# Attention stage: value bias folded into the output bias, value evacuation moved from the vector engine to the scalar engine, and one slot of the spare-bank schedule reordered

A Trainium2 kernel in raw Bass, reviewed for correctness before it was run.

## The reference

~~~python
import numpy as np
import jax
import jax.numpy as jnp
def _softmax(x, axis=-1):
    return jax.nn.softmax(x, axis=axis)
def _gelu(x):
    return jax.nn.gelu(x, approximate=True)
def _silu(x):
    return jax.nn.silu(x)
def _sigmoid(x):
    return jax.nn.sigmoid(x)
def _layernorm(x, axis=-1, eps=1e-05):
    m = jnp.mean(x, axis=axis, keepdims=True)
    v = jnp.var(x, axis=axis, keepdims=True)
    return (x - m) / jnp.sqrt(v + eps)
def _scatter_add(tgt, idx, src, axis=0):
    return tgt.at[idx].add(src)
def _segment_sum(src, seg, n):
    return jax.ops.segment_sum(src, seg, n)
kernel_name = 'mk_decoder_postln_d1_seqx_r8_3428fa'
def setup_inputs(seed: int=0):
    np.random.seed(seed)
    _w = jnp.asarray
    def _rec_inputs():
        import jax
        import jax.numpy as jnp
        _rk = jax.random.key(seed)
        x = -0.0005207 + 1.001 * jax.random.normal(jax.random.fold_in(_rk, 1), (128, 64, 128), jnp.float32)
        _lenS = 64 - jax.random.randint(jax.random.fold_in(_rk, 7), (128,), 0, max(1, 64 // 4) + 1, jnp.int32)
        _lenS2 = 64 - jax.random.randint(jax.random.fold_in(_rk, 8), (128,), 0, max(1, 64 // 4) + 1, jnp.int32)
        _ctx_512P = jax.random.normal(jax.random.fold_in(_rk, 11), (128, 16, 64), jnp.float32)
        _ctx_512c = jax.random.dirichlet(jax.random.fold_in(_rk, 511), 0.3 * jnp.ones((16,), jnp.float32), (128, 64))
        _ctx_512t = jnp.einsum('bsk,bkd->bsd', _ctx_512c, _ctx_512P)
        _ctx_512t = _ctx_512t * jax.lax.rsqrt(jnp.mean(jnp.square(_ctx_512t)) + 1e-12) * 0.953939
        ctx_512 = 0.502058 + 0.29099 * (_ctx_512t + 0.3 * jax.random.normal(jax.random.fold_in(_rk, 611), (128, 64, 64), jnp.float32))
        itok_BxS2xS_0_7 = jax.random.randint(jax.random.fold_in(_rk, 12), (128, 64, 64), 0, 8, jnp.int32)
        return (x, ctx_512, itok_BxS2xS_0_7)
    x, ctx_512, itok_BxS2xS_0_7 = _rec_inputs()
    def _L0_attn_setup():
        import jax, jax.numpy as jnp
        import numpy as np
        import math
        D_MODEL = 128
        N_HEADS = 16
        HEAD_DIM = D_MODEL // N_HEADS
        FACTOR = 5
        B, L = (4, 512)
        key = jax.random.key(seed)
        ks = jax.random.split(key, 10)
        s = 1.0 / math.sqrt(D_MODEL)
        U = min(FACTOR * int(math.ceil(math.log(L))), L)
        return {'x': jax.random.normal(ks[0], (B, L, D_MODEL), dtype=jnp.float32), 'Wq': jax.random.normal(ks[1], (D_MODEL, D_MODEL), dtype=jnp.float32) * s, 'bq': jnp.zeros((D_MODEL,), jnp.float32), 'Wk': jax.random.normal(ks[2], (D_MODEL, D_MODEL), dtype=jnp.float32) * s, 'bk': jnp.zeros((D_MODEL,), jnp.float32), 'Wv': jax.random.normal(ks[3], (D_MODEL, D_MODEL), dtype=jnp.float32) * s, 'bv': jnp.zeros((D_MODEL,), jnp.float32), 'Wo': jax.random.normal(ks[4], (D_MODEL, D_MODEL), dtype=jnp.float32) * s, 'bo': jnp.zeros((D_MODEL,), jnp.float32), 'sample_idx': jax.random.permutation(ks[5], L)[:U].astype(jnp.int32)}
    _L0_attn_all = _L0_attn_setup()
    _L0_attn_in = {k: v for k, v in _L0_attn_all.items() if k in ('Wq', 'bq', 'Wk', 'bk', 'Wv', 'bv', 'Wo', 'bo', 'sample_idx')}
    del _L0_attn_all
    def _L0_xattn_setup():
        import jax, jax.numpy as jnp
        import numpy as np
        key = jax.random.key(seed)
        k1, k2, k3, k4, k5 = jax.random.split(key, 5)
        B, K, S, E, I, D = (4, 2, 64, 8, 128, 256)
        x = jax.random.normal(k1, (B, S, I), dtype=jnp.float32)
        weights = jax.random.uniform(k2, (B, K, S), dtype=jnp.float32)
        ensembles = jax.random.randint(k3, (B, K, S), 0, E, dtype=jnp.int64)
        lim1 = float(np.sqrt(6.0 / (D + I)))
        proj_in = jax.random.uniform(k4, (E, D, I), dtype=jnp.float32, minval=-lim1, maxval=lim1)
        proj_out = jax.random.uniform(k5, (E, I, D), dtype=jnp.float32, minval=-lim1, maxval=lim1)
        return {'x': x, 'weights': weights, 'ensembles': ensembles, 'proj_in': proj_in, 'proj_out': proj_out}
    _L0_xattn_all = _L0_xattn_setup()
    _L0_xattn_in = {k: v for k, v in _L0_xattn_all.items() if k in ('proj_in', 'proj_out')}
    del _L0_xattn_all
    def _L0_ffn_setup():
        import jax, jax.numpy as jnp
        import numpy as np
        B, S, D = (2, 256, 128)
        E, K, F = (16, 2, 64)
        FS = 128
        key = jax.random.key(seed)
        ks = jax.random.split(key, 8)
        def w(k, shape, fan_in):
            return jax.random.normal(k, shape, jnp.float32) / np.sqrt(fan_in).astype(np.float32)
        return {'x': jax.random.normal(ks[0], (B, S, D), jnp.float32), 'Wr': w(ks[1], (D, E), D), 'Wg': w(ks[2], (E, D, F), D), 'Wu': w(ks[3], (E, D, F), D), 'Wd': w(ks[4], (E, F, D), F), 'Sg': w(ks[5], (D, FS), D), 'Su': w(ks[6], (D, FS), D), 'Sd': w(ks[7], (FS, D), FS)}
    _L0_ffn_all = _L0_ffn_setup()
    _L0_ffn_in = {k: v for k, v in _L0_ffn_all.items() if k in ('Wr', 'Wg', 'Wu', 'Wd', 'Sg', 'Su', 'Sd')}
    del _L0_ffn_all
    return {'x': x, 'ctx_512': ctx_512, 'itok_BxS2xS_0_7': itok_BxS2xS_0_7, 'L0_attn_Wq': _L0_attn_in['Wq'], 'L0_attn_bq': _L0_attn_in['bq'], 'L0_attn_Wk': _L0_attn_in['Wk'], 'L0_attn_bk': _L0_attn_in['bk'], 'L0_attn_Wv': _L0_attn_in['Wv'], 'L0_attn_bv': _L0_attn_in['bv'], 'L0_attn_Wo': _L0_attn_in['Wo'], 'L0_attn_bo': _L0_attn_in['bo'], 'L0_attn_sample_idx': _L0_attn_in['sample_idx'], 'L0_xattn_proj_in': _L0_xattn_in['proj_in'], 'L0_xattn_proj_out': _L0_xattn_in['proj_out'], 'L0_ffn_Wr': _L0_ffn_in['Wr'], 'L0_ffn_Wg': _L0_ffn_in['Wg'], 'L0_ffn_Wu': _L0_ffn_in['Wu'], 'L0_ffn_Wd': _L0_ffn_in['Wd'], 'L0_ffn_Sg': _L0_ffn_in['Sg'], 'L0_ffn_Su': _L0_ffn_in['Su'], 'L0_ffn_Sd': _L0_ffn_in['Sd']}
def reference(x, ctx_512, itok_BxS2xS_0_7, L0_attn_Wq, L0_attn_bq, L0_attn_Wk, L0_attn_bk, L0_attn_Wv, L0_attn_bv, L0_attn_Wo, L0_attn_bo, L0_attn_sample_idx, L0_xattn_proj_in, L0_xattn_proj_out, L0_ffn_Wr, L0_ffn_Wg, L0_ffn_Wu, L0_ffn_Wd, L0_ffn_Sg, L0_ffn_Su, L0_ffn_Sd):
    import jax
    import jax.numpy as jnp
    def _L0_attn_ref(x, Wq, bq, Wk, bk, Wv, bv, Wo, bo, sample_idx):
        import jax, jax.numpy as jnp
        import numpy as np
        import math
        D_MODEL = 128
        N_HEADS = 16
        HEAD_DIM = D_MODEL // N_HEADS
        FACTOR = 5
        B, L = (4, 512)
        Bv, Lv, _ = x.shape
        scale = HEAD_DIM ** (-0.5)
        U = min(FACTOR * int(math.ceil(math.log(Lv))), Lv)
        def proj(W, b):
            y = jnp.einsum('bld,de->ble', x, W) + b
            return y.reshape(Bv, Lv, N_HEADS, HEAD_DIM).transpose(0, 2, 1, 3)
        Q = proj(Wq, bq)
        K = proj(Wk, bk)
        V = proj(Wv, bv)
        K_sample = K[:, :, sample_idx, :]
        QK_s = jnp.einsum('bhld,bhsd->bhls', Q, K_sample) * scale
        M = QK_s.max(axis=-1) - QK_s.mean(axis=-1)
        _, top_idx = jax.lax.top_k(M, U)
        Q_red = jnp.take_along_axis(Q, top_idx[..., None], axis=2)
        scores = jnp.einsum('bhud,bhld->bhul', Q_red, K) * scale
        attn = jax.nn.softmax(scores, axis=-1)
        out_red = jnp.einsum('bhul,bhld->bhud', attn, V)
        out = jnp.broadcast_to(V.mean(axis=2, keepdims=True), (Bv, N_HEADS, Lv, HEAD_DIM))
        bi = jnp.arange(Bv)[:, None, None]
        hi = jnp.arange(N_HEADS)[None, :, None]
        out = out.at[bi, hi, top_idx].set(out_red)
        out = out.transpose(0, 2, 1, 3).reshape(Bv, Lv, D_MODEL)
        return jnp.einsum('bld,de->ble', out, Wo) + bo
    def _L0_xattn_ref(x, weights, ensembles, proj_in, proj_out):
        import jax, jax.numpy as jnp
        import numpy as np
        E = proj_in.shape[0]
        h = jax.nn.relu(jnp.einsum('edi,bsi->bsed', proj_in, x))
        o = jnp.einsum('eid,bsed->bsei', proj_out, h)
        onehot = jax.nn.one_hot(ensembles, E, dtype=x.dtype)
        gate = jnp.einsum('bks,bkse->bse', weights, onehot)
        return jnp.einsum('bsei,bse->bsi', o, gate)
    def _L0_ffn_ref(x, Wr, Wg, Wu, Wd, Sg, Su, Sd):
        import jax, jax.numpy as jnp
        import numpy as np
        B, S, D = (2, 256, 128)
        E, K, F = (16, 2, 64)
        FS = 128
        b, s, d = x.shape
        T = b * s
        xf = x.reshape(T, d)
        shared = jax.nn.silu(xf @ Sg) * (xf @ Su) @ Sd
        probs = jax.nn.softmax(xf @ Wr, axis=-1)
        topk_p, topk_i = jax.lax.top_k(probs, K)
        n_exp = Wr.shape[1]
        cw = jnp.zeros((T, n_exp), x.dtype).at[jnp.arange(T)[:, None], topk_i].add(topk_p)
        def step(acc, ew):
            wg, wu, wd, c = ew
            y = jax.nn.silu(xf @ wg) * (xf @ wu) @ wd
            return (acc + y * c[:, None], None)
        routed, _ = jax.lax.scan(step, jnp.zeros_like(xf), (Wg, Wu, Wd, cw.T))
        return (routed + shared).reshape(b, s, d)
    x = _layernorm(x + _L0_attn_ref(x, L0_attn_Wq, L0_attn_bq, L0_attn_Wk, L0_attn_bk, L0_attn_Wv, L0_attn_bv, L0_attn_Wo, L0_attn_bo, L0_attn_sample_idx), axis=-1)
    x = _layernorm(x + _L0_xattn_ref(x, ctx_512, itok_BxS2xS_0_7, L0_xattn_proj_in, L0_xattn_proj_out), axis=-1)
    x = _layernorm(x + _L0_ffn_ref(x, L0_ffn_Wr, L0_ffn_Wg, L0_ffn_Wu, L0_ffn_Wd, L0_ffn_Sg, L0_ffn_Su, L0_ffn_Sd), axis=-1)
    return x
_drawn_inputs = setup_inputs
def setup_inputs(seed=0):
    import zlib
    import numpy as np
    out = dict(_drawn_inputs(seed))
    spreads = {'L0_attn_bq': (0.0, 0.1),
     'L0_attn_bk': (0.0, 0.1),
     'L0_attn_bv': (0.0, 0.1),
     'L0_attn_bo': (0.0, 0.1)}
    factors = {}
    for name, (base, spread) in spreads.items():
        noise = np.random.default_rng([zlib.crc32(name.encode()), seed]).standard_normal(out[name].shape)
        drawn = base * np.exp(spread * noise) if base else spread * noise
        out[name] = jnp.asarray(drawn.astype(out[name].dtype))
    for name, factor in factors.items():
        out[name] = (out[name] * factor).astype(out[name].dtype)
    return out
~~~

## The kernel before

This version passed the check below.

Parts that the change does not touch are left out, as marked.

~~~python
from contextlib import ExitStack
import concourse.bass as bass
from concourse import mybir
F32 = mybir.dt.float32
F32R = mybir.dt.float32r
F16 = mybir.dt.float16
BF16 = mybir.dt.bfloat16
I32 = mybir.dt.int32
U32 = mybir.dt.uint32
ALU = mybir.AluOpType
ACT = mybir.ActivationFunctionType
X_AXIS = mybir.AxisListType.X
P = 128
B = 128
L = 64
D = 128
H = 16
HD = D // H
NS = 35
NTOP = 25
TC = 4
BC = 2 * TC
CW = TC * P
NCH = B // BC
UNITS = 2 * TC
KW = L + NS + 2
SW = L + NS + 1
SCALE = float(HD) ** -0.5
BIG = 3.0e38
EPS = 1e-5
# ... lines 31 to 40 left out
    def settle(self):
        self.engine.wait_ge(self.semaphore, self.n)
    def restart(self):
        self.settle()
        self.engine.sem_clear(self.semaphore)
        self.n = 0
SLOTS = [
    ["A xT", "F mT", "A xS"],
    ["A q", "A k0"],
    ["A v", "A k1"],
    ["A sq0", "A sq1", "F sel"],
    ["A sq2", "A sq3", "A sk00", "A sk01"],
    ["F aT", "A sk10", "A sk11", "F y"],
    ["A sk20", "A sk21", "A vm"],
    ["A sk30", "A sk31", "F x1T"],
]
class Plan:
    def __init__(self, slots):
        self.slots = slots
        every = [n for s in slots for n in s]
        self.items = {"A": [n for n in every if n[0] == "A"], "F": [n for n in every if n[0] == "F"], "AF": every}
        assert len(every) % 2 == 0
    def at(self, c, name):
        a, f, af = (self.items[i] for i in ("A", "F", "AF"))
        if isinstance(c, int) and c <= 0:
# ... lines 66 to 74 left out
ATTENTION = Plan(SLOTS)
# ... lines 76 to 86 left out
def attention(nc, k, x, wq, bq, wk, bk, wv, bv, wo, bo, sample_idx):
    with ExitStack() as ctx:
        def sb(name, shape, dt=F32):
            return ctx.enter_context(nc.sbuf_tensor(name, shape, dt))
        def ps(name, shape, dt=F32):
            return ctx.enter_context(nc.psum_tensor(name, shape, dt))
        def sem(name):
            return ctx.enter_context(nc.semaphore(name))
        X, XTh, XTl, ident = k.X, k.XTh, k.XTl, k.ident
        Wq, Wk, Wv, Wo = (sb(n, [P, D]) for n in ("Wq", "Wk", "Wv", "Wo"))
        Wqs = sb("Wqs", [P, D])
        bqc, bkc, bqs = sb("bqc", [P, 1]), sb("bkc", [P, 1]), sb("bqs", [P, 1])
        bvf = sb("bvf", [P, D])
        bvh = sb("bvh", [P, H // 2, HD])
        bof = sb("bof", [P, D])
        idx = sb("idx", [P, NS], I32)
        idf, neg = sb("idf", [P, NS]), sb("neg", [P, NS])
        lrow = sb("lrow", [P, 1], I32)
        lrowf = sb("lrowf", [P, 1])
        hot, cnt = sb("hot", [P, NS]), sb("cnt", [P, 1])
        SELW = NS + 2
        selbd = sb("selbd", [P, 2, SELW])
        rep = sb("rep", [P, 4, 4, P], F16)
        xin = sb("xin", [P, 2, TC, D])
        xb = sb("xb", [P, 2, TC, D])
        xT = sb("xT", [P, BC, KW])
        qhi, qlo = sb("qhi", [P, BC, L], F16), sb("qlo", [P, BC, L], F16)
        khi, klo = sb("khi", [P, BC, KW], F16), sb("klo", [P, BC, KW], F16)
        QS = sb("QS", [P, 2, 4, BC, L], F16)
        KS = sb("KS", [P, 2, 4, BC, SW], F16)
        VB = sb("VB", [P, 2, BC, H // 2, 2 * (HD + 1)])
        att = sb("att", [P, 2, TC, D])
        nmax, smax = sb("nmax", [P, 2, 8]), sb("smax", [P, 2, 8])
        PR = sb("PR", [P, 2, 8, L])
        PT = sb("PT", [P, 2, 4, P])
        M = sb("M", [P, 2, TC * H])
        ROUNDS = (NTOP + 7) // 8
        NSENT = 8 * ROUNDS - NTOP
# ... lines 125 to 128 left out
        selT = sb("selT", [P, TC * H])
        O9 = sb("O9", [P, 2, TC, H, HD + 1])
        rden = sb("rden", [P, TC, H])
        onorm = sb("onorm", [P, TC, H, HD])
        attT = sb("attT", [P, CW])
        y = sb("y", [P, TC, D])
        stats, mv = sb("stats", [P, TC, 6]), sb("mv", [P, TC, 2])
        vare, rstd = sb("vare", [P, TC, 1]), sb("rstd", [P, TC, 1])
        nmean, shift = sb("nmean", [P, TC, 1]), sb("shift", [P, TC, 1])
        x1s, x1T = sb("x1s", [P, TC, D]), sb("x1T", [P, CW])
        psS = [ps(f"psS{i}", [P, 2, 512]) for i in range(2)]
        psP = ps("psP", [P, 4, P])
        psO = ps("psO", [P, H * (HD + 1)])
        spare = [ps(f"spare{i}", [P, 512]) for i in range(2)]
        loaded = sem("weights_loaded")
        consts = sem("constants_made")
        folded = sem("constants_folded")
        x_loaded = [sem(f"x_loaded{i}") for i in range(2)]
        xb_made = sem("x_plus_bias_made")
        filled = [sem(f"spare{i}_filled") for i in range(2)]
        emptied = [sem(f"spare{i}_emptied") for i in range(2)]
        hi_made = sem("high_parts_made")
        scored = sem("scores_filled")
        scores_read = sem("scores_read")
        shifted = sem("scores_shifted")
        probs = sem("probabilities_made")
        turned = sem("probabilities_turned")
        turned_kept = sem("turned_probabilities_in_sbuf")
        weighed = sem("values_weighed")
        out_read = sem("output_tile_read")
        chosen_made = sem("choice_made")
        mixed = sem("heads_mixed")
        var_made = sem("variance_made")
        rstd_made = sem("rstd_made")
        x1_made = sem("x1_made")
        x1_kept = sem("x1_kept")
        shift_made = sem("shift_made")
        hi_kept, lo_kept = sem("x1_high_part_kept"), sem("x1_low_part_kept")
        own_v = sem("vector_results")
        block = ctx.enter_context(nc.Block())
        @block.sync
        def _(sp):
            for dst, src in ((Wq, wq), (Wk, wk), (Wv, wv), (Wo, wo)):
                sp.dma_start(dst[:], src).then_inc(loaded, 16)
            sp.dma_start(bqc[:], bq.rearrange("(e a) -> e a", a=1)).then_inc(loaded, 16)
            sp.dma_start(bkc[:], bk.rearrange("(e a) -> e a", a=1)).then_inc(loaded, 16)
            sp.dma_start(bvf[:], bv.partition_broadcast(P)).then_inc(loaded, 16)
            sp.dma_start(bof[:], bo.partition_broadcast(P)).then_inc(loaded, 16)
            sp.dma_start(idx[:], sample_idx.partition_broadcast(P)).then_inc(loaded, 16)
            def load(c, par):
                for b2 in range(2):
                    src = x[bass.ds(BC * c, BC)].rearrange("(t b) l d -> b l t d", b=2)
                    sp.dma_start(xin[L * b2:L * b2 + L, par], src[b2]).then_inc(x_loaded[par], 16)
            load(0, 0)
            load(1, 1)
            with sp.Fori(0, (NCH - 2) // 2) as pair:
                sp.wait_ge(xb_made, 2 * pair + 1)
                load(2 * pair + 2, 0)
                sp.wait_ge(xb_made, 2 * pair + 2)
                load(2 * pair + 3, 1)
        @block.gpsimd
        def _(pool):
# ... lines 191 to 195 left out
            pool.memset(selbd[:], 0.0).then_inc(consts, 1)
            pool.memset(VB[:], 0.0).then_inc(consts, 1)
            pool.memset(top0[:], BIG).then_inc(consts, 1)
            pool.memset(rstd[:], 0.0).then_inc(x1_kept, 1)
            pool.wait_ge(consts, 6)
            for half in range(2):
                pool.memset(VB[L * half:L * half + L, :, :, :, (HD + 1) * half + HD], 1.0).then_inc(consts, 1)
                pool.wait_ge(consts, 7 + half)
            for kind, (k0, k1) in enumerate(((0, 1), (2, 3), (0, 2), (1, 3))):
                for t in range(4):
# ... lines 206 to 209 left out
            def body(c, par, scores, prepare, finish):
# ... lines 211 to 216 left out
                    pool.wait_ge(x1_made, c)
                    pool.tensor_copy(X[:, bass.ds((c - 1) * TC, TC), :], x1s[:]).then_inc(x1_kept, 1)
                    pool.wait_ge(hi_kept, c)
                    chunk = bass.ds((c - 1) * CW, CW)
                    pool.tensor_tensor(XTl[:, chunk], x1T[:], XTh[:, chunk].bitcast(F32), ALU.subtract
                                       ).then_inc(lo_kept, 1)
                if prepare:
                    pool.wait_ge(x_loaded[n], loads_of(c + 1, n))
                    b, m = spare_bank(c, "A xS")
                    pool.wait_ge(emptied[b], m)
                    bias = bof[:].rearrange("p (a d) -> p a d", a=1).to_broadcast([P, TC, D])
                    pool.tensor_tensor(xb[:, n], xin[:, n], bias, ALU.add).then_inc(xb_made, 1)
            pool.wait_ge(loaded, 16 * 9)
            run_bodies(pool, body)
            pool.wait_ge(x1_kept, NCH + 1)
            pool.wait_ge(lo_kept, NCH)
        @block.tensor
        def _(pe):
            pe.wait_ge(consts, 24)
            pe.wait_ge(folded, 10)
            pe.wait_ge(loaded, 16 * 9)
            def body(c, par, scores, prepare, finish):
                nxt = prv = 1 - par
                def item(name):
                    b, n = spare_bank(c, name)
                    bank = spare[b]
                    wait(pe, emptied[b], n - 1)
                    def kept(earlier):
                        b2, n2 = spare_bank(c, earlier)
                        if b2 != b:
                            pe.wait_ge(emptied[b2], n2)
                    if name == "A xT":
                        pe.wait_ge(x_loaded[nxt], loads_of(c + 1, nxt))
                        for t in range(TC):
                            last = pe.transpose(bank[:, P * t:P * t + P], xin[:, nxt, t], ident[:])
                    elif name == "A xS":
                        for t in range(TC):
                            last = pe.matmul(bank[:, 2 * SELW * t:2 * SELW * (t + 1)], xin[:, nxt, t],
                                             selbd[:].rearrange("p b s -> p (b s)"), start=True, stop=True)
                    elif name == "A q":
# ... lines 257 to 308 left out
                def score(u):
                    t, jp = u // 2, u % 2
                    if u == 0:
                        if isinstance(c, int) and c == 0:
                            for name in ("A sk30", "A sk31"):
                                b, n = spare_bank(-1, name)
                                pe.wait_ge(emptied[b], n)
                        else:
                            pe.wait_ge(probs, UNITS * c)
# ... lines 318 to 334 left out
                def weigh(u):
# ... lines 336 to 340 left out
                    for q in range(4):
                        for b2 in range(2):
                            last = pe.matmul(
                                psO[L * b2:L * b2 + L, 18 * (4 * jp + q):18 * (4 * jp + q + 1)],
                                PT[:, v % 2, q, L * b2:L * b2 + L], VB[:, vp, 2 * t + b2, 4 * jp + q, :],
                                start=True, stop=True)
                    last.then_inc(weighed, 1)
# ... lines 348 to 350 left out
                    if (scores and u >= 1) or (u == 0 and finish):
                        turn(u)
                    names = ATTENTION.now(u, prepare, finish)
                    for name in names[:2]:
                        item(name)
                    if (scores and u >= 2) or (u < 2 and finish):
                        weigh(u)
                    for name in names[2:]:
                        item(name)
            run_bodies(pe, body)
        @block.scalar
        def _(act):
            act.wait_ge(folded, 10)
            act.wait_ge(loaded, 16 * 9)
            def body(c, par, scores, prepare, finish):
                nxt = 1 - par
                def item(name):
                    if name in ("A v", "A vm", "F mT", "F sel", "F y"):
                        return
                    b, n = spare_bank(c, name)
                    bank = spare[b]
                    act.wait_ge(filled[b], n)
                    if name == "A xT":
                        act.copy(xT[:, :, 0:L], bank[:].rearrange("p (b l) -> p b l", l=L)).then_inc(emptied[b], 1)
                    elif name == "A xS":
                        act.copy(xT[:, :, L:KW], bank[:, 0:BC * SELW].rearrange("p (b s) -> p b s", s=SELW)
                                 ).then_inc(emptied[b], 1)
                    elif name == "A q":
                        act.activation(qhi[:], bank[:].rearrange("p (b l) -> p b l", l=L), ACT.Identity,
                                       bias=bqs[:, 0:1]).then_inc(hi_made, 1)
                    elif name in ("A k0", "A k1"):
                        h = int(name[-1])
                        act.activation(khi[:, 4 * h:4 * h + 4], bank[:, 0:4 * KW].rearrange("p (b s) -> p b s", s=KW),
                                       ACT.Identity, bias=bkc[:, 0:1]).then_inc(hi_made, 1)
                    elif name[:4] == "A sq":
                        act.copy(QS[:, nxt, int(name[4])], bank[:].rearrange("p (b l) -> p b l", l=L)
                                 ).then_inc(emptied[b], 1)
                    elif name[:4] == "A sk":
                        t, h = int(name[4]), int(name[5])
                        act.copy(KS[:, nxt, t, 4 * h:4 * h + 4], bank[:, 0:4 * SW].rearrange("p (b s) -> p b s", s=SW)
                                 ).then_inc(emptied[b], 1)
                    elif name == "F aT":
                        act.copy(attT[:], bank[:]).then_inc(emptied[b], 1)
                    elif name == "F x1T":
                        act.copy(x1T[:], bank[:]).then_inc(emptied[b], 1)
                        act.wait_ge(emptied[b], n)
                        act.copy(XTh[:, bass.ds((c - 1) * CW, CW)], x1T[:]).then_inc(hi_kept, 1)
                for u in range(UNITS):
                    g = UNITS * c + u
                    if (scores and u >= 1) or (u == 0 and finish):
                        act.wait_ge(turned, g)
                        wait(act, weighed, g - 2)
                        act.copy(PT[:, (u - 1) % 2], psP[:]).then_inc(turned_kept, 1)
                    names = ATTENTION.now(u, prepare, finish)
                    for name in names:
# ... lines 406 to 416 left out
                        last.then_inc(x1_made, 1)
                    if "F x1T" in names:
                        item("F x1T")
            run_bodies(act, body)
        @block.vector
        def _(dve):
            own = Own(dve, own_v)
            tt, ts, stt = dve.tensor_tensor, dve.tensor_scalar, dve.scalar_tensor_tensor
            dve.wait_ge(loaded, 16 * 9)
            dve.wait_ge(consts, 24)
            ts(Wqs[:], Wq[:], SCALE, None, ALU.mult).then_inc(folded, 1)
            ts(bqs[:], bqc[:], SCALE, None, ALU.mult).then_inc(folded, 1)
            bvp = bvf[:].rearrange("p (a b d) -> p a b d", b=2, d=HD)
            for half in range(2):
                dve.tensor_copy(bvh[L * half:L * half + L], bvp[L * half:L * half + L, :, half, :]).then_inc(folded, 1)
            own.add(dve.tensor_copy(idf[:], idx[:]))
            own.add(dve.tensor_copy(lrowf[:], lrow[:]))
            own.settle()
            own.add(ts(neg[:], idf[:], 0.0, float(L), ALU.is_lt, ALU.mult))
            own.settle()
            own.add(tt(idf[:], idf[:], neg[:], ALU.add))
            own.settle()
            own.add(ts(idf[:], idf[:], 0.0, float(L - 1), ALU.max, ALU.min))
            own.settle()
            own.add(ts(hot[:], idf[:], lrowf[:, 0:1], None, ALU.is_equal))
            own.settle()
            own.add(dve.reduce_sum(cnt[:], hot[:], axis=X_AXIS))
            own.settle()
            for half in range(2):
                rows = slice(L * half, L * half + L)
                dve.tensor_copy(selbd[rows, half, 0:NS], hot[rows]).then_inc(folded, 1)
                ts(selbd[rows, half, NS:NS + 1], cnt[rows], 1.0 / NS, None, ALU.mult).then_inc(folded, 1)
                dve.memset(selbd[rows, half, NS + 1:NS + 2], 1.0 / L).then_inc(folded, 1)
            own.restart()
            def body(c, par, scores, prepare, finish):
                nxt = prv = 1 - par
                def unit(u):
# ... lines 454 to 461 left out
                    pr = PR[:, u % 2].rearrange("p (j t) l -> p j t l", j=2)
                    tt(pr, s[:, :, :, 0:L], nm.to_broadcast([P, 2, 4, L]), ALU.add).then_inc(shifted, 1)
                    m = M[:, par, 8 * u:8 * u + 8].rearrange("p (j t) -> p j t", j=2)
                    tt(m, sm[:, :, :, 0], s[:, :, :, SW - 1], ALU.subtract).then_inc(scores_read, 1)
                def read_out(u):
                    tile = (u - 4) // 2 % TC
                    dve.wait_ge(weighed, UNITS * c + u - 2)
                    dve.tensor_copy(O9[:, par if u >= 4 else prv, tile].rearrange("p h d -> p (h d)"),
                                    psO[:]).then_inc(out_read, 1)
                def low(name):
                    b, n = spare_bank(c, name)
                    dve.wait_ge(hi_made, 3 * (c + 1) + 1 + ("A q", "A k0", "A k1").index(name))
                    if name == "A q":
                        stt(qlo[:], spare[b][:].rearrange("p (b l) -> p b l", l=L), bqs[:, 0:1], qhi[:],
                            ALU.add, ALU.subtract).then_inc(emptied[b], 1)
                    else:
                        h = int(name[-1])
                        stt(klo[:, 4 * h:4 * h + 4], spare[b][:, 0:4 * KW].rearrange("p (b s) -> p b s", s=KW),
                            bkc[:, 0:1], khi[:, 4 * h:4 * h + 4], ALU.add, ALU.subtract).then_inc(emptied[b], 1)
                def took(name):
                    b, n = spare_bank(c, name)
                    dve.wait_ge(filled[b], n)
                    return spare[b], emptied[b]
                def take_measures():
                    bank, done = took("F mT")
                    own.add(dve.tensor_copy(top0[0:L, 0:L], bank[0:L, 0:L]))
                    own.add(dve.tensor_copy(top0[L:P, 0:L], bank[0:L, L:P]))
                    dve.tensor_copy(freeing[:], bank[0:1, 0:1]).then_inc(done, 1)
                def choose(first, last):
                    for r in range(first, last):
# ... lines 492 to 499 left out
                def take_choice():
                    bank, done = took("F sel")
                    own.add(dve.tensor_copy(selT[0:L], bank[0:L, 0:L]))
                    own.add(dve.tensor_copy(selT[L:P], bank[0:L, L:P]))
                    dve.tensor_copy(freeing[:], bank[0:1, 0:1]).then_inc(done, 1)
                def mix():
                    dve.wait_ge(out_read, TC * c)
# ... lines 507 to 511 left out
                    mask = selT[:].bitcast(U32).rearrange("p (h a) -> p h a", a=1).to_broadcast([P, TC * H, HD])
                    dve.copy_predicated(att[:, prv].rearrange("p t (h d) -> p (t h) d", d=HD), mask,
                                        onorm[:].rearrange("p t h d -> p (t h) d")).then_inc(mixed, 1)
                def residual():
                    bank, done = took("F y")
                    dve.wait_ge(xb_made, c)
                    tt(y[:], bank[:].rearrange("p (t d) -> p t d", t=TC), xb[:, prv], ALU.add).then_inc(done, 1)
                def variance():
                    b, n = spare_bank(c, "F y")
                    dve.wait_ge(emptied[b], n)
                    for t in range(TC):
                        own.add(dve.bn_stats(stats[:, t], y[:, t]))
                    own.settle()
                    for t in range(TC):
                        own.add(dve.bn_aggr(mv[:, t], stats[:, t]))
                    own.settle()
                    ts(nmean[:], mv[:, :, 0:1], -1.0, None, ALU.mult).then_inc(var_made, 1)
                    ts(vare[:], mv[:, :, 1:2], EPS, None, ALU.add).then_inc(var_made, 1)
                def values():
                    bank, done = took("A v")
                    for half in range(2):
                        r = slice(L * half, L * half + L)
                        last = tt(VB[r, nxt, :, :, (HD + 1) * half:(HD + 1) * half + HD],
                                  bank[r].rearrange("p (b h d) -> p b h d", b=BC, d=HD),
                                  bvh[r].rearrange("p (a h) d -> p a h d", a=1).to_broadcast([L, BC, H // 2, HD]),
                                  ALU.add)
                    last.then_inc(done, 1)
                def value_means():
                    bank, done = took("A vm")
                    tt(att[:, nxt], bank[:].rearrange("p (t d) -> p t d", t=TC),
                       bvf[:].rearrange("p (a d) -> p a d", a=1).to_broadcast([P, TC, D]), ALU.add).then_inc(done, 1)
                for u in range(UNITS):
                    if finish and u == 6:
                        residual()
                        variance()
                    if u % 2 == 0 and ((scores and u >= 4) or (finish and u <= 2)):
                        read_out(u)
                    if finish and u == 4:
                        take_choice()
                    if scores:
                        unit(u)
                    if finish and u == 0:
                        take_measures()
                        choose(0, 2)
                    if prepare and u == 1:
                        low("A q")
                        low("A k0")
                    if finish and u == 1:
                        choose(2, 3)
                    if prepare and u == 2:
                        values()
                        low("A k1")
                    if finish and u == 2:
                        choose(3, ROUNDS)
                    if finish and u == 4:
                        mix()
                    if prepare and u == 6:
                        value_means()
                if own.n:
                    own.restart()
            run_bodies(dve, body)
E1, HID1 = 8, 256
U1 = E1 * HID1 // P
E2, F2 = 16, 64
LAG1 = 3
POOL1 = (11, 12, 13, 15)
GATED = Plan([[], [], [], ["F oT0", "F oT1"], [], [], [], [], [], ["F xT"], [], ["F rt", "A sum"], [], [], [], ["F cT"]])
PART = 32
PIECE = 4
def gated_experts(nc, k, ctx_w, itok, w_in, w_out, wr):
    with ExitStack() as ctx:
        def sb(name, shape, dt=F32):
            return ctx.enter_context(nc.sbuf_tensor(name, shape, dt))
        def ps(name, shape, dt=F32):
            return ctx.enter_context(nc.psum_tensor(name, shape, dt))
        def sem(name):
            return ctx.enter_context(nc.semaphore(name))
# ... lines 589 to 600 left out
        GT = sb("GT", [3 * PART, 2, TC * L], BF16)
# ... lines 602 to 654 left out
        @block.sync
        def _(sp):
            def load(c, par):
                for src, dst in ((ctx_w, wts), (itok, ids)):
                    for b2 in range(2):
                        part = src[bass.ds(BC * c, BC)].rearrange("(t b) k s -> b k t s", b=2)[b2]
                        sp.dma_start(dst[L * b2:L * b2 + L, par], part).then_inc(gates_loaded[par], 16)
            load(0, 0)
            load(1, 1)
            for n, (w, i) in enumerate(pieces):
                if n >= 4:
                    sp.wait_ge(w_lo, n - 3)
                src = (w_in, w_out)[w]
                sp.dma_start(stage[:, n % 4], src[:, PIECE * i:PIECE * (i + 1), :]).then_inc(staged[n % 4], 16)
            sp.dma_start(Wr[:], wr).then_inc(loaded, 16)
            with sp.Fori(0, (NCH - 2) // 2) as pair:
                sp.wait_ge(masked, 2 * pair + 1)
                load(2 * pair + 2, 0)
                sp.wait_ge(masked, 2 * pair + 2)
                load(2 * pair + 3, 1)
        @block.gpsimd
        def _(pool):
# ... lines 677 to 680 left out
            for half in range(2):
                v = row_of[L * half:L * half + L, :, E1 * half:E1 * half + E1]
                pool.affine_select(out=v, in_=v, compare_op=ALU.not_equal, fill=1.0, base=0,
                                   pattern=[[1, E1], [-1, E1]], channel_multiplier=0).then_inc(consts, 1)
                pool.wait_ge(consts, 4 + half)
            for part in range(3):
                v = pick_row[:, :, 0]
# ... lines 688 to 725 left out
        def _(pe):
            pe.wait_ge(consts, 8)
            pe.wait_ge(spread_consts, 4)
            pe.wait_ge(loaded, 16)
            pe.wait_ge(w_lo, len(pieces))
            def body(c, par, scores, prepare, finish):
                nxt = prv = 1 - par
                def kept(name):
                    b, n = GATED.at(c, name)
                    pe.wait_ge(emptied[b], n)
                def item(name):
                    b, n = GATED.at(c, name)
                    bank = spare[b]
                    wait(pe, emptied[b], n - 1)
                    if name == "A sum":
                        pe.wait_ge(masked, c + 2)
# ... lines 742 to 802 left out
        def _(act):
            for n, (w, i) in enumerate(pieces):
                act.wait_ge(staged[n % 4], 16 * (n // 4 + 1))
                act.copy((Wih, Woh)[w][:, PIECE * i:PIECE * (i + 1)], stage[:, n % 4]).then_inc(w_hi, 1)
            act.wait_ge(spread_consts, 4)
            def body(c, par, scores, prepare, finish):
# ... lines 809 to 813 left out
                def high(u):
                    g = U1 * c + u
                    act.wait_ge(gated, g + 1)
                    wait(act, added, g - 3)
                    act.copy(hh[:, u % 4], hg[:, u % 4]).then_inc(hi_made, 1)
                def keep_gate(u):
                    g = U1 // 2 * c + (u + 1) // 2
                    act.wait_ge(spread, g + 1)
                    wait(act, gated, 2 * g - 2)
                    act.copy(gs[:, (u + 1) // 2 % 2], psG[(u + 1) // 2 % 2][:]).then_inc(gs_kept, 1)
                for u in range(U1):
                    if u == LAG1 and finish:
                        act.wait_ge(added, U1 * c)
                        act.copy(oT[:], psO[prv][:]).then_inc(oT_kept, 1)
                    if u % 2 == 1 and (scores if u < U1 - 1 else prepare):
                        keep_gate(u)
# ... lines 830 to 835 left out
                    if u == 12 and prepare:
                        bank, _ = copied("A sum")
                        act.copy(GT[0:2 * E1, nxt], bank[0:2 * E1, 0:TC * L]).then_inc(gates_high, 1)
                    if u == 10 and finish:
                        bank, done = copied("F xT")
                        act.copy(x2T[:], bank[:]).then_inc(done, 1)
                        b, n = GATED.at(c, "F xT")
                        act.wait_ge(emptied[b], n)
                        act.copy(XTh[:, bass.ds((c - 1) * CW, CW)], x2T[:]).then_inc(xh_kept, 1)
                    if scores:
                        high(u)
                    if u == 12 and finish:
                        act.wait_ge(x2_made, 2 * c)
                        act.copy(X[:, bass.ds((c - 1) * TC, TC), :], x2s[:]).then_inc(x2_kept, 1)
                        act.wait_ge(shifted, c)
                        act.activation(lg[:], lg[:], ACT.Exp).then_inc(raised, 1)
                    if u == 15 and finish:
                        bank, done = copied("F cT")
                        act.copy(CWT[0:3 * E2, bass.ds((c - 1) * CW, CW)], bank[0:3 * E2]).then_inc(done, 1)
            run_bodies(act, body)
            act.wait_ge(x2_kept, NCH)
        @block.vector
        def _(dve):
# ... lines 859 to 872 left out
            def body(c, par, scores, prepare, finish):
                nxt = prv = 1 - par
                def took(name):
                    b, n = GATED.at(c, name)
                    dve.wait_ge(filled[b], n)
# ... lines 878 to 894 left out
                def step(u, place):
# ... lines 896 to 901 left out
                    elif at == (13, 0) and prepare:
                        bank, done = took("A sum")
                        tt(gr[PART:PART + 2 * E1], bank[0:2 * E1, 0:TC * L], GT[0:2 * E1, nxt], ALU.subtract
                           ).then_inc(done, 1)
                    elif at == (13, 1) and prepare:
                        b, n = GATED.at(c, "A sum")
                        dve.wait_ge(emptied[b], n)
                        tt(GT[2 * PART:2 * PART + 2 * E1, nxt], gr[PART:PART + 2 * E1],
                           GT[PART:PART + 2 * E1, nxt], ALU.subtract).then_inc(gates_made, 1)
                    if not finish:
                        return
                    if at == (4, 1):
                        for half, name in enumerate(("F oT0", "F oT1")):
                            bank, done = took(name)
                            tiles = TC // 2
                            tt(y[:, tiles * half:tiles * (half + 1)],
                               bank[:, 0:tiles * D].rearrange("p (t d) -> p t d", t=tiles),
                               X[:, bass.ds((c - 1) * TC + tiles * half, tiles), :], ALU.add).then_inc(done, 1)
                    elif at == (4, 2):
                        for name in ("F oT0", "F oT1"):
                            b, n = GATED.at(c, name)
                            dve.wait_ge(emptied[b], n)
                        for t in range(TC):
                            own.add(dve.bn_stats(stats[:, t], y[:, t]))
# ... lines 926 to 937 left out
                    elif at == (12, 1):
                        bank, done = took("F rt")
                        s = bank[:, 0:TC * E2].rearrange("p (t e) -> p t e", e=E2)
                        own.settle()
                        tt(lg[:], s, lmax[:].to_broadcast([P, TC, E2]), ALU.add).then_inc(shifted, 1)
                        dve.tensor_copy(freeing[:], bank[0:1, 0:1]).then_inc(done, 1)
                    elif at == (13, 0):
                        dve.wait_ge(raised, c)
# ... lines 946 to 984 left out
def routed_experts(nc, k, w_gate, w_up, w_down, out):
    with ExitStack() as ctx:
        def sb(name, shape, dt=F32):
            return ctx.enter_context(nc.sbuf_tensor(name, shape, dt))
        def ps(name, shape, dt=F32):
            return ctx.enter_context(nc.psum_tensor(name, shape, dt))
        def sem(name):
            return ctx.enter_context(nc.semaphore(name))
# ... lines 993 to 1000 left out
        STAGES = len(stage)
# ... lines 1002 to 1044 left out
        @block.sync
        def _(sp):
            for n, (name, i) in enumerate(pieces):
                if n >= STAGES:
                    sp.wait_ge(w_lo, n - STAGES + 1)
                sp.dma_start(stage[n % STAGES], sources[name][:, PIECE2 * i:PIECE2 * (i + 1), :]
                             ).then_inc(staged[n % STAGES], 16)
            def body(c, par, scores, finish):
                if finish:
                    prv = 1 - par
                    sp.wait_ge(x3_made, c)
                    dst = out[bass.ds(BC * (c - 1), BC)].rearrange("(t b) l d -> b l t d", b=2)
                    for b2 in range(2):
                        sp.dma_start(dst[b2], x3s[L * b2:L * b2 + L, prv]).then_inc(stored[prv], 16)
            run(sp, body)
            for par in range(2):
                sp.wait_ge(stored[par], 32 * (NCH // 2 + 1))
        @block.gpsimd
        def _(pool):
# ... lines 1064 to 1127 left out
        def _(act):
            for n, (name, i) in enumerate(pieces):
                act.wait_ge(staged[n % STAGES], 16 * (n // STAGES + 1))
                act.copy(parts[name][0][:, PIECE2 * i:PIECE2 * (i + 1)], stage[n % STAGES]).then_inc(w_hi, 1)
            def body(c, par, scores, finish):
                prv = 1 - par
# ... lines 1134 to 1138 left out
                def high(j):
                    g, v = U2 * c + j - 1, (j - 1) % U2
                    act.wait_ge(gated, g + 1)
                    wait(act, added, g - RING2 + 1)
                    act.copy(hh[:, ring(par if j else prv, v)], hg[:, v % 3]).then_inc(hi_made, 1)
                for j in range(U2):
                    if scores:
# ... lines 1146 to 1148 left out
                    if j == LAG2 and finish:
                        act.wait_ge(added, U2 * c)
                        act.copy(oT[:], psO[prv][:]).then_inc(oT_kept, 1)
                    if j == U2 - 1 and finish:
                        act.wait_ge(shift_made, c)
# ... lines 1154 to 1218 left out
def setup(nc, ctx):
    k = Kept()
    k.X = ctx.enter_context(nc.sbuf_tensor("X", [P, NCH * TC, D], F32))
    k.XTh = ctx.enter_context(nc.sbuf_tensor("XTh", [P, NCH * CW], F32R))
    k.XTl = ctx.enter_context(nc.sbuf_tensor("XTl", [P, NCH * CW], F32R))
    k.ident = ctx.enter_context(nc.sbuf_tensor("ident", [P, P], F32))
    k.minus_half = ctx.enter_context(nc.sbuf_tensor("minus_half", [P, TC, 1], F32))
    made = ctx.enter_context(nc.semaphore("identity_made"))
# ... lines 1227 to 1236 left out
def program(nc, a, out):
    with ExitStack() as ctx:
# ... lines 1239 to 1241 left out
        k.CWT = ctx.enter_context(nc.sbuf_tensor("CWT", [P, NCH * CW], BF16))
        gated_experts(nc, k, a["ctx_512"], a["itok_BxS2xS_0_7"], a["w_in"], a["w_out"], a["L0_ffn_Wr"])
        routed_experts(nc, k, a["w_gate"], a["w_up"], a["w_down"], out)
def kernel(**inputs):
# ... lines 1246 to 1258 left out
    for name, value in v.items():
        arrays["in_" + name] = np.ascontiguousarray(value)
        aps[name] = nc.dram_tensor("in_" + name, value.shape, mybir.dt.from_np(value.dtype),
                                   kind="ExternalInput").ap()
    out = nc.dram_tensor("out", (B, L, D), F32, kind="ExternalOutput").ap()
# ... lines 1264 to 1266 left out
~~~

## The change

Each row's attention weights sum to one, and the fallback row is a plain mean of V. The value bias therefore adds `bv @ Wo` to every output row, and this term can be added once to `bof`. A single start-up matmul into `psO` forms the term. With no bias left to add, evacuating "A v" and "A vm" is a plain copy, so it moves from the vector engine to the scalar engine. "F y" also moves ahead of "A sk11", so the residual can start earlier.

~~~diff
--- before.py
+++ after.py
@@ -49,9 +49,9 @@
     ["A q", "A k0"],
     ["A v", "A k1"],
     ["A sq0", "A sq1", "F sel"],
     ["A sq2", "A sq3", "A sk00", "A sk01"],
-    ["F aT", "A sk10", "A sk11", "F y"],
+    ["F aT", "A sk10", "F y", "A sk11"],
     ["A sk20", "A sk21", "A vm"],
     ["A sk30", "A sk31", "F x1T"],
 ]
 class Plan:
@@ -95,10 +95,9 @@
         X, XTh, XTl, ident = k.X, k.XTh, k.XTl, k.ident
         Wq, Wk, Wv, Wo = (sb(n, [P, D]) for n in ("Wq", "Wk", "Wv", "Wo"))
         Wqs = sb("Wqs", [P, D])
         bqc, bkc, bqs = sb("bqc", [P, 1]), sb("bkc", [P, 1]), sb("bqs", [P, 1])
-        bvf = sb("bvf", [P, D])
-        bvh = sb("bvh", [P, H // 2, HD])
+        bvc = sb("bvc", [P, 1])
         bof = sb("bof", [P, D])
         idx = sb("idx", [P, NS], I32)
         idf, neg = sb("idf", [P, NS]), sb("neg", [P, NS])
         lrow = sb("lrow", [P, 1], I32)
@@ -142,8 +141,9 @@
         spare = [ps(f"spare{i}", [P, 512]) for i in range(2)]
         loaded = sem("weights_loaded")
         consts = sem("constants_made")
         folded = sem("constants_folded")
+        bias_through = sem("value_bias_through_output_weights")
         x_loaded = [sem(f"x_loaded{i}") for i in range(2)]
         xb_made = sem("x_plus_bias_made")
         filled = [sem(f"spare{i}_filled") for i in range(2)]
         emptied = [sem(f"spare{i}_emptied") for i in range(2)]
@@ -164,16 +164,17 @@
         x1_kept = sem("x1_kept")
         shift_made = sem("shift_made")
         hi_kept, lo_kept = sem("x1_high_part_kept"), sem("x1_low_part_kept")
         own_v = sem("vector_results")
+        FOLDED = 9
         block = ctx.enter_context(nc.Block())
         @block.sync
         def _(sp):
             for dst, src in ((Wq, wq), (Wk, wk), (Wv, wv), (Wo, wo)):
                 sp.dma_start(dst[:], src).then_inc(loaded, 16)
             sp.dma_start(bqc[:], bq.rearrange("(e a) -> e a", a=1)).then_inc(loaded, 16)
             sp.dma_start(bkc[:], bk.rearrange("(e a) -> e a", a=1)).then_inc(loaded, 16)
-            sp.dma_start(bvf[:], bv.partition_broadcast(P)).then_inc(loaded, 16)
+            sp.dma_start(bvc[:], bv.rearrange("(e a) -> e a", a=1)).then_inc(loaded, 16)
             sp.dma_start(bof[:], bo.partition_broadcast(P)).then_inc(loaded, 16)
             sp.dma_start(idx[:], sample_idx.partition_broadcast(P)).then_inc(loaded, 16)
             def load(c, par):
                 for b2 in range(2):
@@ -225,17 +226,19 @@
                     b, m = spare_bank(c, "A xS")
                     pool.wait_ge(emptied[b], m)
                     bias = bof[:].rearrange("p (a d) -> p a d", a=1).to_broadcast([P, TC, D])
                     pool.tensor_tensor(xb[:, n], xin[:, n], bias, ALU.add).then_inc(xb_made, 1)
-            pool.wait_ge(loaded, 16 * 9)
+            pool.wait_ge(folded, FOLDED)
             run_bodies(pool, body)
             pool.wait_ge(x1_kept, NCH + 1)
             pool.wait_ge(lo_kept, NCH)
         @block.tensor
         def _(pe):
+            pe.wait_ge(loaded, 16 * 9)
+            pe.matmul(psO[:, 0:D], bvc[:].to_broadcast([P, P]), Wo[:], start=True, stop=True
+                      ).then_inc(bias_through, 1)
             pe.wait_ge(consts, 24)
-            pe.wait_ge(folded, 10)
-            pe.wait_ge(loaded, 16 * 9)
+            pe.wait_ge(folded, FOLDED)
             def body(c, par, scores, prepare, finish):
                 nxt = prv = 1 - par
                 def item(name):
                     b, n = spare_bank(c, name)
@@ -359,14 +362,14 @@
                         item(name)
             run_bodies(pe, body)
         @block.scalar
         def _(act):
-            act.wait_ge(folded, 10)
+            act.wait_ge(folded, FOLDED)
             act.wait_ge(loaded, 16 * 9)
             def body(c, par, scores, prepare, finish):
                 nxt = 1 - par
                 def item(name):
-                    if name in ("A v", "A vm", "F mT", "F sel", "F y"):
+                    if name in ("F mT", "F sel", "F y"):
                         return
                     b, n = spare_bank(c, name)
                     bank = spare[b]
                     act.wait_ge(filled[b], n)
@@ -381,8 +384,16 @@
                     elif name in ("A k0", "A k1"):
                         h = int(name[-1])
                         act.activation(khi[:, 4 * h:4 * h + 4], bank[:, 0:4 * KW].rearrange("p (b s) -> p b s", s=KW),
                                        ACT.Identity, bias=bkc[:, 0:1]).then_inc(hi_made, 1)
+                    elif name == "A v":
+                        for half in range(2):
+                            r = slice(L * half, L * half + L)
+                            last = act.copy(VB[r, nxt, :, :, (HD + 1) * half:(HD + 1) * half + HD],
+                                            bank[r].rearrange("p (b h d) -> p b h d", b=BC, d=HD))
+                        last.then_inc(emptied[b], 1)
+                    elif name == "A vm":
+                        act.copy(att[:, nxt], bank[:].rearrange("p (t d) -> p t d", t=TC)).then_inc(emptied[b], 1)
                     elif name[:4] == "A sq":
                         act.copy(QS[:, nxt, int(name[4])], bank[:].rearrange("p (b l) -> p b l", l=L)
                                  ).then_inc(emptied[b], 1)
                     elif name[:4] == "A sk":
@@ -425,11 +436,10 @@
             dve.wait_ge(loaded, 16 * 9)
             dve.wait_ge(consts, 24)
             ts(Wqs[:], Wq[:], SCALE, None, ALU.mult).then_inc(folded, 1)
             ts(bqs[:], bqc[:], SCALE, None, ALU.mult).then_inc(folded, 1)
-            bvp = bvf[:].rearrange("p (a b d) -> p a b d", b=2, d=HD)
-            for half in range(2):
-                dve.tensor_copy(bvh[L * half:L * half + L], bvp[L * half:L * half + L, :, half, :]).then_inc(folded, 1)
+            dve.wait_ge(bias_through, 1)
+            tt(bof[:], bof[:], psO[:, 0:D], ALU.add).then_inc(folded, 1)
             own.add(dve.tensor_copy(idf[:], idx[:]))
             own.add(dve.tensor_copy(lrowf[:], lrow[:]))
             own.settle()
             own.add(ts(neg[:], idf[:], 0.0, float(L), ALU.is_lt, ALU.mult))
@@ -526,21 +536,8 @@
                         own.add(dve.bn_aggr(mv[:, t], stats[:, t]))
                     own.settle()
                     ts(nmean[:], mv[:, :, 0:1], -1.0, None, ALU.mult).then_inc(var_made, 1)
                     ts(vare[:], mv[:, :, 1:2], EPS, None, ALU.add).then_inc(var_made, 1)
-                def values():
-                    bank, done = took("A v")
-                    for half in range(2):
-                        r = slice(L * half, L * half + L)
-                        last = tt(VB[r, nxt, :, :, (HD + 1) * half:(HD + 1) * half + HD],
-                                  bank[r].rearrange("p (b h d) -> p b h d", b=BC, d=HD),
-                                  bvh[r].rearrange("p (a h) d -> p a h d", a=1).to_broadcast([L, BC, H // 2, HD]),
-                                  ALU.add)
-                    last.then_inc(done, 1)
-                def value_means():
-                    bank, done = took("A vm")
-                    tt(att[:, nxt], bank[:].rearrange("p (t d) -> p t d", t=TC),
-                       bvf[:].rearrange("p (a d) -> p a d", a=1).to_broadcast([P, TC, D]), ALU.add).then_inc(done, 1)
                 for u in range(UNITS):
                     if finish and u == 6:
                         residual()
                         variance()
@@ -558,16 +555,13 @@
                         low("A k0")
                     if finish and u == 1:
                         choose(2, 3)
                     if prepare and u == 2:
-                        values()
                         low("A k1")
                     if finish and u == 2:
                         choose(3, ROUNDS)
                     if finish and u == 4:
                         mix()
-                    if prepare and u == 6:
-                        value_means()
                 if own.n:
                     own.restart()
             run_bodies(dve, body)
 E1, HID1 = 8, 256
~~~

## The check

The check is the build for the chip, then a run in the instruction-level simulator with its race detector on. The run must end, and the outputs must be finite and agree with the reference within bounds. The ways it can end:

A. it passes
B. a data race: two accesses to the same memory (SBUF, PSUM or DRAM) that nothing orders, a PSUM bank conflict among them
C. a semaphore race: a wait that different increments can meet, or an increment or clear that is not ordered with a wait and can change what the wait sees
D. deadlock or hang: instructions wait on each other for ever, whether the build finds the cycle, the simulator stops, or the run times out
E. NaN or inf turns up in an output or on the way
F. wrong values: finite, but they differ from the reference by more than the check allows
G. a read of memory that was never written or still holds another tile's data, or an access out of bounds
H. the build refuses the kernel: no space, an operand or instruction that the hardware rules do not allow, or a check of the builder such as low-precision accumulation
I. the chip stops the program with an error

## The review, before the run

**Algebra and layout.** `bvc` holds bv[e] on partition e, and `Wo` is [e, d]. The matmul with `bvc[:].to_broadcast([P, P])` as the stationary operand gives the sum over e of bv[e]·Wo[e, d] on all 128 rows. Both output paths, softmax-weighted V and mean V, lose exactly bv. `bof` reaches the result only through `xb` in `residual()`, so the term is added once. Top-k selection uses only Q and K and does not change.

**Start-up counts.** There are still nine loads, so `16 * 9` holds. `folded` receives Wqs, bqs and bof (3), plus 2 × 3 for `selbd`. That makes 9, equal to `FOLDED`.

**Start-up cycle.** PE waits only for `loaded` before its matmul. DVE waits for `loaded`, `consts` 24 and `bias_through`. Pool makes its constants before it waits for `folded`. There is no cycle.

**`psO` and `bof`.** PE writes `psO`, DVE reads it after `bias_through`, and PE waits for `folded` before any `weigh`. Pool now reads `bof` after `folded`, so it follows both the DMA and the in-place add. That add has one PSUM input, which the Trainium skill's PSUM page allows. Each `weigh` uses `start=True`, so the old contents do not matter.

**Spare banks.** The slots hold 24 items: 19 A and 5 F. The A-only and F-only orders do not change, so only the combined order differs.
- aT is at position 14 (bank 0), sk10 at 15 (bank 1), y at 16 (bank 0), sk11 at 17 (bank 1) and sk20 at 18 (bank 0).
- y now shares aT's bank, so `kept` adds no wait for aT. `wait(pe, emptied[b], n - 1)` is then exactly aT's emptying, and attT is ready.
- sk20 waits for the residual's increment, and sk11 waits for sk10's.
- ACT and DVE both increment `emptied[0]`, but a PE fill separates each pair of increments, so no wait can be met by the wrong one.
- `variance()` looks its bank up by name.

**VB.** ACT writes `VB[.., nxt]` in slot 2, and chunk c-1 used the same half. At u=2 ACT has already passed `wait(act, weighed, g - 2)`, which is 8c, so every `weigh` of chunk c-1 is done. PE's sq0 uses the same bank as v two items later and waits for v's emptying, so later `weigh` calls see the data. Pool's zeros and ones are ordered through `consts`, DVE and `folded`. The first half's copy has no increment, but the second follows it on the in-order scalar queue, as in the old DVE form.

**att.** ACT writes `att[:, nxt]` in slot 6. The earlier `mix()` and the aT transposes of that half precede it through `mixed` and `filled`. PE's sk31 waits for vm's emptying, and later `filled` waits carry that to DVE's `mix()` two bodies on.

**New blocking on ACT.** In slot 6 ACT now waits for vm, which PE issues after `weigh(6)`.
- `weigh(6)` covers unit 4 and needs DVE's `read_out(6)`.
- `read_out(6)` follows `residual()` and needs `weighed` ≥ 8c+4, reached by `weigh(5)`. Neither needs ACT's unit-6 exponential.
- y is issued in slot 5 after aT, which ACT copied in slot 5.
- In slot 2, A v needs only `low("A q")` from DVE's u=1. No cycle appears.

**Removed DVE waits.** `low("A k1")` still waits on `hi_made`, and ACT increments that only after `filled`. The three `hi_made` increments per body do not change.

**Shapes.** ACT's value copy is [64, 8, 8, 8] on both sides, at the same start partition, 0 or 64. Outer strides 144 and 18 merge. The vm copy is [128, 4, 128]. All are fp32.

**Numerics.** The change only regroups fp32 additions. It shifts results at rounding level.

**Least trusted.** The stationary operand of the start-up matmul has step 0. No shown instruction uses one, though the shown rules do not forbid it. After it comes the PE/ACT/DVE ring in slots 5 and 6, part of whose code is left out.

Chances: A 0.88, B 0.03, C 0.01, D 0.02, E 0.01, F 0.02, G 0.01, H 0.02, I 0.00.

Forecast: A

## The result

The version passed the check.

## Which parts matter

Each of these was run through the same check:

- the change without its part at lines 363 to 368 (from `act.wait_ge(folded, 10)`) of the kernel before: deadlocked ("DeadlockException: Deadlock detected! / simulate(): machine quiescent with 18 timeline(s) still parked — deadlock: /   core 0 I-1924: parked on SemWait { wait: SyncWait { sync_type: semaphore, id: 103, ant_name: Some("constants_folded"), wait_mode: sem_ge_imm, wait_value: Some(10), wait_reg: None }, receive_overhead_ns: 4 }")

## Why

**The result.** The version passed. One run with a part left out is shown, and it settles the start-up count.

**Count of `folded`.** The kernel before made ten increments: Wqs, bqs, two `bvh` copies and six `selbd` writes. The new one drops the two `bvh` copies and adds `tt(bof[:], bof[:], psO[:, 0:D], ALU.add).then_inc(folded, 1)`. That makes 2 + 1 + 6 = 9, which is `FOLDED = 9`.

The run without the part at lines 363 to 368 kept `act.wait_ge(folded, 10)`. In code order the waiter is the first line of the scalar block. The increments it needs come later, in the vector block's start-up code, and the last of them is the ninth, `dve.memset(selbd[rows, half, NS + 1:NS + 2], 1.0 / L).then_inc(folded, 1)`. Nothing raises the semaphore after that. So the scalar engine waits for an increment that does not exist, and the run ended with `constants_folded` and `wait_value: Some(10)`. Pool and PE use `FOLDED`, so only the scalar line could hold that wait.

The same part also took "A v" and "A vm" out of the scalar engine's skip list. With the wait corrected but the list unchanged, no engine would empty those banks, and PE would stall at the next use of the bank. Not run.

**Start-up order.** PE issues the bias matmul after `pe.wait_ge(loaded, 16 * 9)` and before `pe.wait_ge(folded, FOLDED)`. DVE's `dve.wait_ge(bias_through, 1)` stands before its add to `bof`. With the matmul below PE's wait on `folded`, DVE would wait for PE and PE for DVE. Not run.

**`bof`.** Pool reads it after `pool.wait_ge(folded, FOLDED)`, so after the in-place add. Pool's wait on `emptied` for "A xS" gives a second order, since the scalar engine empties that bank only after its own wait on `folded`.

**`VB[:, nxt]`.** At u = 2 of body c, g = 8c + 2. The copy to `PT` comes first and needs `wait(act, weighed, g - 2)`, that is 8c. By then PE has finished every `weigh` of chunk c-1, the last user of that half. An "A v" placed in slot 0 or 1 would not get this bound from that wait. Not run.

**`att[:, nxt]`.** The scalar engine's own copy of "F aT" in slot 5 waits for `filled`, so PE has read that half before "A vm" overwrites it in slot 6. `mix()` raises `mixed`; PE's wait on it before "F aT" is in a part left out, so that order is inferred.

**Spare banks.** Each item is still emptied once. Counted from 0 in the combined list, aT is 14, sk10 is 15, y is 16 and sk11 is 17. If banks alternate by position, y follows aT on one bank, and `wait(pe, emptied[b], n - 1)` covers aT.

**Numbers.** Softmax weights sum to one, and the fallback is a mean, so bv adds bv @ Wo to every row. Selection uses only Q and K. In exact arithmetic the result is unchanged, so the change alters only fp32 rounding.

**Not settled.** `Plan.at` is partly left out, so the alternation of banks is inferred. No run isolates the reordered slot, the `VB` order or the `att` order; the passing run covers them only together.

## On a chip

The bias matmul's stationary operand, `bvc[:].to_broadcast([P, P])`, has a step of 0. No skill page gives a measurement of one, so the simulator pass leaves it open on silicon.

## The review in hindsight

The review was right. The step that a run bears out is its count: "`folded` receives Wqs, bqs and bof (3), plus 2 × 3 for `selbd`. That makes 9, equal to `FOLDED`." The run that kept the old wait of 10 deadlocked on exactly that semaphore, so the count was one place where this change could have hung.

The second useful step was to name, for each buffer moved to the scalar engine, what already orders its write: `wait(act, weighed, g - 2)` for `VB`, and the chain through `mixed` and `filled` for `att`. The old order had come from waits in the vector engine's own stream, such as `read_out`. After a move to another engine that order has to be shown again for each buffer; here waits already in the code gave it.

One small flaw: the bank numbers for aT, sk10, y, sk11 and sk20 are stated as fact, though they rest on banks alternating by position. Nothing in the result speaks against them.

The least trust went to the step-0 stationary operand. The build and the simulator accepted it.

## What to carry to other kernels

When a change adds or removes start-up steps that raise a shared semaphore, recount the increments and compare the sum with every wait on it, on every engine. One wait left at 10 against nine increments deadlocked this kernel. When bank evacuation moves to another engine, update that engine's list of skipped items together with the move, and check again what orders the moved writes after the earlier users of each buffer.
